# Latent cross-attention with residual, then a routed mixture-of-experts feed-forward layer

A Trainium2 kernel in raw Bass, and a series of changes to it. Each change is traced through the code, then its result is given.

A four-step software pipeline runs cross-attention, the second normalisation and the routing for 16 batches, and each normalised row, once routed, is scattered to four expert slots in `scatter_rows`. A second pipeline applies the two shared weight sets, and a third runs 80 expert tiles of 128 rows. In `expert_pipeline` each engine steps through the tiles with a fixed lag per stage: load, transpose, `up`, gate, hidden split into high and low halves, `transpose_hidden`, `down`, and a scaled copy that is accumulated into `sums`. Two-deep buffers and PSUM banks alternate with the tile's parity. Counting semaphores order the engines; those in `RS` are split over four ring slots and preset by 16 according to `LAG`, so that one register `r` serves every `RS` wait of the tensor engine in a loop iteration.

## The kernel

This version passes the check below. Parts that the changes do not touch are left out, as marked.

~~~python
from contextlib import ExitStack
import numpy as np
import concourse.bass as bass
from concourse import mybir
ALU = mybir.AluOpType
ACT = mybir.ActivationFunctionType
AX = mybir.AxisListType
F32 = mybir.dt.float32
F16 = mybir.dt.float16
I32 = mybir.dt.int32
U32 = mybir.dt.uint32
P = 128
B = 16
T = 256
L = 64
NE = 16
NU = NE + 2
NF = 176
FC = NF // 2
NG = 4
TOPG = 2
TOPK = 4
EPS = 1e-5
WS = 64.0
REGION = B * P + P
NT = (B * P * TOPK + NE * (P - 1)) // P + 1
NT += -NT % 4
SLOTS = NE * REGION
UP1 = 2 * NF
W13 = 2 * 2 * UP1
W2 = 2 * 2 * T
WU = W13 + W2
ROW32 = T + NE + 1
ROW = 2 * ROW32
TOKENS = B * P
COLS = {}
_at = 0
for _n, _w in (("ident", P), ("mean", P), ("lower", NG * NG), ("rank", TOPK * NE), ("carry", 4 * NE),
               ("base", NE), ("token", B), ("pad", 1), ("tau", NT), ("half", NE), ("gamma", 2 * L), ("beta", 2 * L), ("gb", 2 * L),
               ("thw", L), ("phw", L), ("gw", L), ("wg", 2 * NE), ("outw", P), ("outb", 1), ("thb", 1), ("phb", 1)):
    COLS[_n] = (_at, _at + _w)
    _at += _w
NCOLS = _at
def build(nc, x, ctx_in, params, halves, w13_in, w2_in, out):
    scatter_rows = nc.dram_tensor("slot_rows", (SLOTS + P, ROW32), F32, kind="Internal").ap()
    sums = [nc.dram_tensor(f"sums{j}", (TOKENS + P, T), F32, kind="Internal").ap() for j in range(2)]
    with ExitStack() as stack:
        def sb(name, shape, dt=F32):
            return stack.enter_context(nc.sbuf_tensor(name, shape, dt))
        def sem(name):
            return stack.enter_context(nc.semaphore(name))
        def span(at, n):
            return slice(at, at + n) if isinstance(at, int) else bass.ds(at, n)
        def wait(eng, s, n):
            if not isinstance(n, int) or n > 0:
                eng.wait_ge(s, n)
        def own_wait(eng):
            eng.nop(nofuse=True)
        par = sb("par", [P, NCOLS])
        hal = sb("hal", [P, 3 * P], F16)
        ident16, tri16, ones16 = hal[:, 0:P], hal[:, P:2 * P], hal[:, 2 * P:3 * P]
        def c(name, rows=P):
            a, b = COLS[name]
            return par[0:rows, a:b]
# ... lines 65 to 100 left out
        Q = 4
# ... lines 102 to 145 left out
        hT = sb("hT", [FC, 2, 4 * P], F16)
        m = NT * NE
        ind, indc = ctx_all[0:1, 0:m], ctx_all[0:1, m:2 * m]
        RING = 4
        META = NE + 1
        _at = [0]
        def reuse(n):
            _at[0] += n
            assert _at[0] <= B * T
            return ctx_all[:, _at[0] - n:_at[0]]
        meta = reuse(NT * META)
        xg32 = reuse(RING * ROW32)
        xg = xg32.bitcast(F16).rearrange("p (j c) -> p j c", j=RING)
        xg32 = xg32.rearrange("p (j c) -> p j c", j=RING)
        xT = reuse(2 * 2 * P).bitcast(F16).rearrange("p (j c) -> p j c", j=2)
        y_sb = reuse(2 * T).rearrange("p (j c) -> p j c", j=2)
        part = xT_all[:, :].bitcast(F32).rearrange("p (j b t) -> p j b t", j=2, t=T)
        idx = sb("idx", [P, 2], U32)
        bank = [stack.enter_context(nc.psum_tensor(f"bank{i}", [P, 512], F32)) for i in range(8)]
        TP, GP, SP_, PT, TS, HO, XB, LB = [b[:, :] for b in bank]
        XB16 = XB.bitcast(F16)[:, 0:4 * P]
        par_in, ctx_in_s, wst_in0, wst_in1 = sem("par_in"), sem("ctx_loaded"), sem("wst_in0"), sem("wst_in1")
        x_in = [sem(f"x_in{i}") for i in range(4)]
        wst_in = [wst_in0, wst_in1]
        names = ("stat_done aggr_done r1_eps r1_done wg_hi wg_lo base_set xn_ready xc_ready tp_mm thph_ready g_mm g_ready s_mm max_ready "
                 "p_ready pt_mm pt_ready rs_ready t_mm tx_ready ts_done ta_done tmv_ready st_mm gmv_done vneg_ready "
                 "v_done trs_ready hc_done hpre_ready ht_mm hr_ready o_mm xr_ready st2_done mv2_ready v2_done "
                 "r2_ready xn2_ready hi_ready lo_ready xt_mm xt_ready l_mm lg_ready wh_ready wl_ready "
                 "route_z route_e route_v sel_ready pre_mm pre_read slot_ready scattered zero_set counts_ready "
                 "table_v table_ready tails_in gathered_all out_written acc_v sums_zero meta_set idx_set hidden_used").split()
        S = {n: sem(n) for n in names}
        part_in = [sem(f"part_in{n}") for n in range(2)]
        acc_done = sem("acc_done")
        FFN = "xt_mm xt_ready up_mm silu_ready h_ready hhi_ready hlo_ready ht_mm hT_ready dn_mm y_ready".split()
        SH = {n: sem(f"sh_{n}") for n in FFN}
        EX = {n: sem(f"ex_{n}") for n in FFN}
        LAG = {"xg_in": 0, "xt_ready": 1, "hlo_ready": 2, "hT_ready": 3}
        RS = {n: [sem(f"ex_{n}{m}") for m in range(RING)] for n in LAG}
        def ring_count(name, t, rel=None):
            if isinstance(t, int):
                return 16 * (t // RING + 1) + (16 if t % RING >= RING - LAG[name] else 0)
            m = rel % RING
            return 4 * (t - m) + 16 + (16 if m >= RING - LAG[name] else 0)
        y_out = [sem("y_out0"), sem("y_out1")]
        FIRST, LAST = 4, 16
        STEPS = B + 2
        def pipeline(eng, step):
            for s in range(FIRST):
                step(s, s)
            with eng.Fori(FIRST, LAST - 3, 4) as i:
                for v in range(4):
                    step(i + v, v)
            for s in range(LAST, STEPS):
                step(s, s % 4)
        def does(s, lag):
            return not isinstance(s, int) or 0 <= s - lag < B
        def routes(s, v):
            return v == 1 and (not isinstance(s, int) or s >= 5)
        def expert_pipeline(eng, step, lags=3):
            for s in range(RING):
                step(s, s, None)
            with eng.Fori(RING, NT - RING + 1, RING) as i:
                r = eng.snap(4 * i + 16)
                for v in range(RING):
                    step(i + v, v, r)
            for s in range(NT, NT + lags):
                step(s, s % RING, None)
        def has(s, lag):
            return not isinstance(s, int) or 0 <= s - lag < NT
        def shared_pipeline(eng, step):
            for u in range(2):
                step(0, u)
            with eng.Fori(1, B) as b:
                for u in range(2):
                    step(b, u)
            for u in range(2):
                step(B, u)
        def shared(n, lag):
            return not isinstance(n, int) or 0 <= n - lag < 2 * B
        U, H, Y = [TP, GP], [SP_, PT], [TS, HO]
        X16 = [b.bitcast(F16)[:, 0:4 * P] for b in (XB, LB)]
        H16 = [h.bitcast(F16)[0:FC, 0:4 * P] for h in H]
        block = stack.enter_context(nc.Block())
        @block.sync
        def _(sp):
            sp.dma_start(par[:, :], params).then_inc(par_in, 16)
            sp.dma_start(hal[:, :], halves).then_inc(par_in, 16)
            xv = x.rearrange("b p t -> p b t")
            cv = ctx_in.rearrange("b p t -> p b t")
            x3 = x_all[:, :].rearrange("p (b t) -> p b t", t=T)
            c3 = ctx_all[:, :].rearrange("p (b t) -> p b t", t=T)
            for n in range(4):
                sp.dma_start(x3[:, 4 * n:4 * n + 4, :], xv[:, 4 * n:4 * n + 4, :]).then_inc(x_in[n], 16)
            sp.dma_start(c3, cv).then_inc(ctx_in_s, 16)
            def load_weights(e, j):
                wait(sp, S["wl_ready"], e - 1)
                sp.dma_start(wst13[:, j, :], w13_in[span(e, 1), :, :].rearrange("a p f -> (a p) f")).then_inc(wst_in[j], 16)
                sp.dma_start(wst2[:, j, :], w2_in[span(e, 1), :, :].rearrange("a p f -> (a p) f")).then_inc(wst_in[j], 16)
            for e in range(2):
                load_weights(e, e)
            with sp.Fori(2, NU - 1, 2) as e:
                load_weights(e, 0)
                load_weights(e + 1, 1)
            sp.wait_ge(S["zero_set"], 1)
            for j in range(2):
                sp.dma_start(sums[j].rearrange("(b p) t -> p b t", p=P),
                             zero_sum[:, :].unsqueeze(1).broadcast_to([P, B + 1, T])).then_inc(S["sums_zero"], 16)
            sp.dma_start(scatter_rows[SLOTS:SLOTS + P, :], pad_rows[:, :]).then_inc(S["tails_in"], 16)
            sp.wait_ge(S["counts_ready"], 1)
            with sp.Fori(0, NE) as e:
                n = sp.value_load(cnt_i[0:1, span(e, 1)], min_val=0, max_val=TOKENS)
                sp.dma_start(scatter_rows[bass.ds(e * REGION + n, P), :], pad_rows[:, :]).then_inc(S["tails_in"], 16)
            sp.wait_ge(S["tails_in"], 16 * (NE + 1))
            sp.wait_ge(S["scattered"], 16 * B * TOPK)
            sp.wait_ge(S["table_ready"], 1)
            def load_tile(t, v):
                if not isinstance(t, int) or t >= RING:
                    sp.wait_ge(RS["xt_ready"][v], ring_count("xt_ready", t - RING, v))
                r = sp.value_load(row_i[0:1, span(t, 1)], min_val=0, max_val=SLOTS)
                sp.dma_start(xg32[:, v, :], scatter_rows[bass.ds(r, P), :]).then_inc(RS["xg_in"][v], 16)
            for t in range(RING):
                load_tile(t, t)
            with sp.Fori(RING, NT - RING + 1, RING) as t:
                for v in range(RING):
                    load_tile(t + v, v)
            for j in range(2):
                sp.wait_ge(y_out[j], 8 * NT)
            sv = [a[0:TOKENS, :].rearrange("(b p) t -> p b t", p=P) for a in sums]
            ov = out.rearrange("b p t -> p b t")
            CB = 4
            for n in range(B // CB):
                for j in range(2):
                    if n >= 2:
                        sp.wait_ge(acc_done, n - 1)
                    sp.dma_start(part[:, j, CB * (n % 2):CB * (n % 2) + CB, :], sv[j][:, CB * n:CB * n + CB, :]).then_inc(part_in[n % 2], 16)
            for n in range(B // CB):
                sp.wait_ge(acc_done, n + 1)
                sp.dma_start(ov[:, CB * n:CB * n + CB, :],
                             x_all[:, CB * n * T:CB * (n + 1) * T].rearrange("p (b t) -> p b t", t=T)).then_inc(S["out_written"], 16)
            sp.wait_ge(S["out_written"], 16 * B // CB)
        @block.scalar
        def _(act):
            A = nc.scalar.activation
            act.wait_ge(par_in, 32)
            def weights_high(s, v):
                j = v % 2
                act.wait_ge(wst_in[j], 16 * s + 32 - 16 * j)
                A(w[:, span(s * WU, 2 * UP1)], wst13[:, j, :], ACT.Copy, scale=WS)
                A(w[0:FC, span(s * WU + W13, 2 * T)], wst2[:, j, :], ACT.Copy, scale=WS).then_inc(S["wh_ready"], 1)
            def theta_phi(b, j):
                act.wait_ge(S["tp_mm"], b + 1)
                wait(act, S["s_mm"], b - 1)
                A(th[:, j, :], TP[0:L, 0:T], ACT.Identity, bias=c("thb", L))
                A(ph[:, j, :], TP[0:L, T:2 * T], ACT.Identity, bias=c("phb", L)).then_inc(S["thph_ready"], 1)
            def exps(b, j):
                act.wait_ge(S["max_ready"], b + 1)
                wait(act, S["pt_mm"], b - 1)
                wait(act, S["rs_ready"], b - 1)
                for h in range(2):
                    i = A(p_sb[:, j, h * T:(h + 1) * T], SP_[:, h * T:(h + 1) * T], ACT.Exp,
                          bias=nmax[:, j, h:h + 1], accum_out=psums[:, j, h:h + 1])
                i.then_inc(S["p_ready"], 1)
            def copy_pT(b, j):
                act.wait_ge(S["pt_mm"], b + 1)
                wait(act, S["t_mm"], b - 1)
                A(pT[:, j, :], PT, ACT.Copy).then_inc(S["pt_ready"], 1)
            def relu(b, j):
                act.wait_ge(S["ht_mm"], b + 1)
                wait(act, S["o_mm"], b - 1)
                A(hr[:, j, :], HO[0:L, 0:T], ACT.Relu).then_inc(S["hr_ready"], 1)
            def high(b, j):
                act.wait_ge(S["xn2_ready"], b + 1)
                A(rows_all[:, span(b * ROW, T)], xn2[:, j, :], ACT.Copy).then_inc(S["hi_ready"], 1)
            def step(s, v):
                if does(s, 0):
                    theta_phi(s, v % 2)
                if does(s, 2):
                    high(s - 2, v % 2)
                if does(s, 0):
                    exps(s, v % 2)
                if does(s, 1):
                    relu(s - 1, (v + 1) % 2)
                if does(s, 0):
                    copy_pT(s, v % 2)
                weights_high(s, v)
                if routes(s, v):
                    act.wait_ge(S["route_z"], s - 1)
                    A(qe[:, :], qz[:, :], ACT.Exp).then_inc(S["route_e"], 4)
            pipeline(act, step)
            def gate(G, n, j):
                act.wait_ge(G["up_mm"], n + 1)
                A(silu[:, j, :], U[j][:, 0:NF], ACT.Silu, scale=1 / WS).then_inc(G["silu_ready"], 1)
            def hidden_high(G, n, j):
                act.wait_ge(G["h_ready"], n + 1)
                wait(act, G["ht_mm"], n - 1)
                A(hh[:, j, 0:NF], hid[:, j, :], ACT.Copy).then_inc(G["hhi_ready"], 1)
            def sstep(b, u):
                n = 2 * b + u
                if shared(n, 0):
                    gate(SH, n, u)
                    hidden_high(SH, n, u)
            shared_pipeline(act, sstep)
            def estep(s, v, r):
                k = (v + 1) % 2
                if has(s, 1):
                    gate(EX, s - 1, k)
                if has(s, 3):
                    t = s - 3
                    e = act.value_load(exp_e[0:1, span(t, 1)], min_val=0, max_val=NE - 1)
                    act.wait_ge(EX["dn_mm"], t + 1)
                    wait(act, y_out[k], 8 * (t - k))
                    A(y_sb[:, k, :], Y[k][:, 0:T], ACT.Copy, scale=meta[:, span(t * META + e, 1)]).then_inc(EX["y_ready"], 1)
                if has(s, 1):
                    hidden_high(EX, s - 1, k)
            expert_pipeline(act, estep)
        @block.tensor
        def _(pe):
            mm, tr = nc.tensor.matmul, nc.tensor.transpose
            ident = c("ident")
            pe.wait_ge(par_in, 32)
            pe.wait_ge(ctx_in_s, 16)
            def project(b, j):
                wait(pe, S["thph_ready"], b)
                mm(TP[0:L, 0:T], c("thw"), ctx_all[:, span(b * T, T)], start=True, stop=True)
                pe.wait_ge(S["xn_ready"], b + 1)
                mm(TP[0:L, T:2 * T], c("phw"), xn[:, j, :], start=True, stop=True).then_inc(S["tp_mm"], 1)
                wait(pe, S["g_ready"], b)
                for h in range(2):
                    i = mm(GP[:, h * L:(h + 1) * L], xn[:, j, h * P:(h + 1) * P], c("gw"), start=True, stop=True)
                i.then_inc(S["g_mm"], 1)
            def scores(b, j):
                pe.wait_ge(S["thph_ready"], b + 1)
                wait(pe, S["p_ready"], b)
                for h in range(2):
                    i = mm(SP_[:, h * T:(h + 1) * T], th[:, j, h * P:(h + 1) * P], ph[:, j, :], start=True, stop=True)
                i.then_inc(S["s_mm"], 1)
            def transpose_p(b, j):
                pe.wait_ge(S["p_ready"], b + 1)
                wait(pe, S["pt_ready"], b)
                for h in range(2):
                    for k in range(2):
                        i = tr(PT[:, k * T + h * P:k * T + h * P + P], p_sb[:, j, h * T + k * P:h * T + k * P + P], ident)
                i.then_inc(S["pt_mm"], 1)
# ... lines 389 to 397 left out
            def mean_all(b, j):
                pe.wait_ge(S["tmv_ready"], b + 1)
                mm(TS[:, 2 * L:2 * L + 2], c("mean"), tmv[:, j, :], start=True, stop=True).then_inc(S["st_mm"], 1)
            def transpose_h(b, j):
                pe.wait_ge(S["hpre_ready"], b + 1)
                wait(pe, S["xr_ready"], b)
                own_wait(pe)
                for h in range(2):
                    i = tr(HO[0:L, h * P:(h + 1) * P], hpre[:, j, h * L:(h + 1) * L], ident)
                i.then_inc(S["ht_mm"], 1)
            def project_out(b, j):
                pe.wait_ge(S["hr_ready"], b + 1)
                mm(HO[:, T:2 * T], c("outw", L), hr[:, j, :], start=True, stop=True).then_inc(S["o_mm"], 1)
            def transpose_rows(b):
                pe.wait_ge(S["lo_ready"], b + 1)
                wait(pe, S["xt_ready"], b)
                for k in range(4):
                    i = tr(XB16[:, k * P:(k + 1) * P], rows_all[:, span(b * ROW + k * P, P)], ident16)
                i.then_inc(S["xt_mm"], 1)
            def router(b, u):
                pe.wait_ge(S["xt_ready"], b + 1)
                wait(pe, S["lg_ready"], b)
                if u == 0 and (not isinstance(b, int) or b > 0):
# ... lines 421 to 426 left out
            def count(s):
# ... lines 428 to 435 left out
                i.then_inc(S["pre_mm"], 4)
            def step(s, v):
                j, k = v % 2, (v + 1) % 2
                if does(s, 0):
                    project(s, j)
                if does(s, 1):
                    attend(s - 1, k)
                if does(s, 2):
                    transpose_rows(s - 2)
                if does(s, 0):
                    scores(s, j)
                if does(s, 1):
                    mean_all(s - 1, k)
                if does(s, 2):
                    if not isinstance(s, int) or s == 2:
                        pe.wait_ge(S["wg_lo"], 1)
                    router(s - 2, (v + 2) % 4)
                if does(s, 1):
                    transpose_h(s - 1, k)
                if does(s, 0):
                    transpose_p(s, j)
                if does(s, 1):
                    project_out(s - 1, k)
                if routes(s, v):
                    count(s)
            pipeline(pe, step)
            def up(done, j, xt, wcol):
                for k in range(2):
                    for wpart, part in ((0, 0), (0, 1), (1, 0)):
                        i = mm(U[j][:, 0:UP1], xt(2 * part + k), w[:, span(wcol + (2 * wpart + k) * UP1, UP1)],
                               start=k == 0 and (wpart, part) == (0, 0), stop=k == 1 and wpart == 1)
                i.then_inc(done, 1)
            def transpose_hidden(done, j):
                for k in range(4):
                    i = tr(H16[j][:, k * P:(k + 1) * P], hh[:, j, k * FC:(k + 1) * FC], ident16)
                i.then_inc(done, 1)
            def down(done, j, y, wcol, start, stop):
                for k in range(2):
                    for wpart, part in ((0, 0), (0, 1), (1, 0)):
                        i = mm(y[:, 0:T], hT[:, j, (2 * part + k) * P:(2 * part + k + 1) * P],
                               w[0:FC, span(wcol + W13 + (2 * wpart + k) * T, T)],
                               start=start and k == 0 and (wpart, part) == (0, 0), stop=stop and k == 1 and wpart == 1)
                i.then_inc(done, 1)
            pe.wait_ge(S["wl_ready"], NU)
            for n in ("thph_ready", "g_ready", "p_ready", "pt_ready", "gmv_done", "xr_ready", "xt_ready", "pre_read"):
                pe.wait_ge(S[n], B)
            def sstep(b, u):
                n = 2 * b + u
                if shared(n, 0):
                    wait(pe, SH["h_ready"], n - 1)
                    up(SH["up_mm"], u, lambda k: xT_all[:, span((b * 4 + k) * P, P)], (NE + u) * WU)
                if shared(n, 1):
                    pe.wait_ge(SH["hlo_ready"], n)
                    wait(pe, SH["hT_ready"], n - 2)
                    transpose_hidden(SH["ht_mm"], 1 - u)
                if shared(n, 2):
                    if u == 0:
                        wait(pe, SH["y_ready"], b - 1)
                    pe.wait_ge(SH["hT_ready"], n - 1)
                    down(SH["dn_mm"], u, Y[0], (NE + u) * WU, start=u == 0, stop=u == 1)
            shared_pipeline(pe, sstep)
            pe.wait_ge(S["table_ready"], 1)
            pe.wait_ge(SH["y_ready"], B)
            def estep(s, v, r):
                k = (v + 1) % 2
                def ready(name, lag):
                    t = s - lag
                    pe.wait_ge(RS[name][(v - lag) % RING], ring_count(name, t) if r is None else r)
                if has(s, 3):
                    e = pe.value_load(exp_i[0:1, span(s - 3, 1)], min_val=0, max_val=(NE - 1) * WU)
                    ready("hT_ready", 3)
                    down(EX["dn_mm"], k, Y[k], e, start=True, stop=True)
                if has(s, 0):
                    ready("xg_in", 0)
                    for q in range(4):
                        i = tr(X16[v % 2][:, q * P:(q + 1) * P], xg[:, v, q * P:(q + 1) * P], ident16)
                    i.then_inc(EX["xt_mm"], 1)
                if has(s, 1):
                    e = pe.value_load(exp_i[0:1, span(s - 1, 1)], min_val=0, max_val=(NE - 1) * WU)
                    ready("xt_ready", 1)
                    up(EX["up_mm"], k, lambda q: xT[:, k, q * P:(q + 1) * P], e)
                if has(s, 2):
                    ready("hlo_ready", 2)
                    transpose_hidden(EX["ht_mm"], v % 2)
            expert_pipeline(pe, estep)
        @block.vector
        def _(dve):
            V = nc.vector
            rows3d = rows32[:, :].rearrange("p (b c) -> p b c", c=ROW32)
            rows3 = lambda a, n: a[:, :].rearrange("p (q e) -> p q e", e=n)
            for b in range(B):
                if b % 4 == 0:
                    dve.wait_ge(x_in[b // 4], 16)
                V.bn_stats(st1[:, b, :], x_all[:, b * T:(b + 1) * T]).then_inc(S["stat_done"], 1)
            for b in range(B):
                dve.wait_ge(S["stat_done"], b + 1)
                V.bn_aggr(mv1[:, b, :], st1[:, b, :]).then_inc(S["aggr_done"], 1)
            dve.wait_ge(par_in, 32)
            for name, lag in LAG.items():
                for m in range(RING - lag, RING):
                    dve.sem_inc(RS[name][m], 16)
            V.memset(pad_rows[:, :], 0.0).then_inc(S["meta_set"], 1)
            V.memset(zero_sum[:, :], 0.0)
            V.tensor_copy(rows3d[:, :, ROW32 - 1:ROW32], c("token").unsqueeze(2))
            dve.wait_ge(S["meta_set"], 1)
            V.tensor_copy(pad_rows[:, ROW32 - 1:ROW32], c("pad")).then_inc(S["zero_set"], 1)
            V.tensor_scalar(wg16[:, :, 0:NE], c("wg").rearrange("p (k e) -> p k e", e=NE), WS, None, ALU.mult).then_inc(S["wg_hi"], 1)
            V.tensor_copy(base[:, :], c("base")).then_inc(S["base_set"], 1)
            dve.wait_ge(S["wg_hi"], 1)
# ... lines 545 to 547 left out
            def normalise(b, j):
                wait(dve, S["g_mm"], b - 1)
                V.tensor_scalar(xn[:, j, :], x_all[:, span(b * T, T)], mv1[:, span(b, 1), 0:1].rearrange("p a c -> p (a c)"),
                                r1[:, span(b, 1)], ALU.subtract, ALU.mult).then_inc(S["xn_ready"], 1)
            def values(b, j):
                dve.wait_ge(S["g_mm"], b + 1)
                wait(dve, S["t_mm"], b - 1)
                V.tensor_tensor(g_sb[:, j, :], GP[:, 0:2 * L], c("gb"), ALU.add).then_inc(S["g_ready"], 1)
            def row_max(b, j):
                dve.wait_ge(S["s_mm"], b + 1)
                wait(dve, S["p_ready"], b - 1)
                V.tensor_reduce(nmax[:, j, :], SP_.rearrange("p (h t) -> p h t", h=2), AX.X, ALU.max, negate=True).then_inc(S["max_ready"], 1)
            def latent(b, j):
                dve.wait_ge(S["p_ready"], b + 1)
# ... lines 562 to 574 left out
            def latent_norm(b, j):
                dve.wait_ge(S["st_mm"], b + 1)
                V.tensor_copy(gmv[:, j, :], TS[:, 2 * L:2 * L + 2]).then_inc(S["gmv_done"], 1)
                dve.wait_ge(S["gmv_done"], b + 1)
                wait(dve, S["trs_ready"], b - 1)
                V.scalar_tensor_tensor(vneg[:, j:j + 1], gmv[:, j, 0:1], gmv[:, j, 0:1], gmv[:, j, 1:2],
                                       ALU.mult, ALU.subtract).then_inc(S["vneg_ready"], 1)
                V.scalar_tensor_tensor(hc[:, j, :], tx[:, j, :], gmv[:, j, 0:1], c("gamma"), ALU.subtract, ALU.mult).then_inc(S["hc_done"], 1)
            def latent_out(b, j):
                dve.wait_ge(S["hc_done"], b + 1)
                dve.wait_ge(S["trs_ready"], b + 1)
                wait(dve, S["ht_mm"], b - 1)
                V.scalar_tensor_tensor(hpre[:, j, :], hc[:, j, :], trs[:, j:j + 1], c("beta"), ALU.mult, ALU.add).then_inc(S["hpre_ready"], 1)
            def residual(b, j):
                dve.wait_ge(S["o_mm"], b + 1)
                dve.wait_ge(S["xc_ready"], b + 1)
                xs = x_all[:, span(b * T, T)]
                V.scalar_tensor_tensor(xs, HO[:, T:2 * T], c("outb"), xs, ALU.add, ALU.add).then_inc(S["xr_ready"], 1)
            def stats2(b, j):
                dve.wait_ge(S["xr_ready"], b + 1)
                own_wait(dve)
                V.bn_stats(st2[:, j, :], x_all[:, span(b * T, T)]).then_inc(S["st2_done"], 1)
                dve.wait_ge(S["st2_done"], b + 1)
                wait(dve, S["r2_ready"], b - 1)
                own_wait(dve)
                V.bn_aggr(mv2[:, j, :], st2[:, j, :]).then_inc(S["mv2_ready"], 1)
            def normalise2(b, j):
                dve.wait_ge(S["r2_ready"], b + 1)
                wait(dve, S["hi_ready"], b - 1)
                V.tensor_scalar(xn2[:, j, :], x_all[:, span(b * T, T)], mv2[:, j, 0:1], r2[:, j:j + 1],
                                ALU.subtract, ALU.mult).then_inc(S["xn2_ready"], 1)
            def low(b, j):
                dve.wait_ge(S["hi_ready"], b + 1)
                V.tensor_tensor(rows_all[:, span(b * ROW + T, T)], xn2[:, j, :], rows_all[:, span(b * ROW, T)],
                                ALU.subtract).then_inc(S["lo_ready"], 1)
            def copy_xT(b):
                dve.wait_ge(S["xt_mm"], b + 1)
                V.tensor_copy(xT_all[:, span(b * 4 * P, 4 * P)], XB16).then_inc(S["xt_ready"], 1)
            def logits(b, u):
                dve.wait_ge(S["l_mm"], b + 1)
                V.tensor_scalar(lg[:, u * NE:(u + 1) * NE], LB[:, u * NE:(u + 1) * NE], 1 / WS, None, ALU.mult).then_inc(S["lg_ready"], 1)
            def weights_low(s, v):
                j = v % 2
                dve.wait_ge(S["wh_ready"], s + 1)
                V.scalar_tensor_tensor(w[:, span(s * WU + 2 * UP1, 2 * UP1)], wst13[:, j, :], WS,
                                       w[:, span(s * WU, 2 * UP1)], ALU.mult, ALU.subtract)
                V.scalar_tensor_tensor(w[0:FC, span(s * WU + W13 + 2 * T, 2 * T)], wst2[:, j, :], WS,
                                       w[0:FC, span(s * WU + W13, 2 * T)], ALU.mult, ALU.subtract).then_inc(S["wl_ready"], 1)
            RV = 28
            def route(s):
                r0 = (s - 5) * (RV // 4)
                def after(n):
                    dve.wait_ge(S["route_v"], r0 + n)
                def bc(a, n):
                    return a.unsqueeze(2).broadcast_to([P, a.shape[1], n])
# ... lines 630 to 679 left out
                after(16)
                V.tensor_scalar(sel16[:, :], sel[:, :], 2.0, None, ALU.is_ge).then_inc(S["sel_ready"], 4)
                V.tensor_scalar(sel[:, :], sel[:, :], 2.0, None, ALU.is_ge).then_inc(S["route_v"], 1)
                after(17)
                V.tensor_tensor_scan(cum[:, :], c("carry"), sel[:, :], 0.0, ALU.mult, ALU.add).then_inc(S["route_v"], 1)
# ... lines 685 to 704 left out
                V.tensor_copy(slot_k[:, span(col, Q * TOPK)], slot_f[:, span(col, Q * TOPK)]).then_inc(S["slot_ready"], 4)
            def step(s, v):
                j, k = v % 2, (v + 1) % 2
                if does(s, 0):
                    normalise(s, j)
                if does(s, 2):
                    normalise2(s - 2, j)
                if does(s, 1):
                    latent(s - 1, k)
                if does(s, 0):
                    values(s, j)
                if does(s, 2):
                    low(s - 2, j)
                if does(s, 0):
                    row_max(s, j)
                if does(s, 1):
                    latent_norm(s - 1, k)
                if does(s, 2):
                    copy_xT(s - 2)
                if does(s, 1):
                    latent_out(s - 1, k)
                weights_low(s, v)
                if does(s, 2):
                    logits(s - 2, (v + 2) % 4)
                if does(s, 1):
                    residual(s - 1, k)
                    stats2(s - 1, k)
                if routes(s, v):
                    route(s)
            pipeline(dve, step)
            tv = [0]
            def link(i):
                tv[0] += 1
                i.then_inc(S["table_v"], 1)
                dve.wait_ge(S["table_v"], tv[0])
# ... lines 740 to 755 left out
            link(V.tensor_tensor(trow[:, :], c("tau", 1), tst0[:, :], ALU.subtract))
            link(V.tensor_scalar(trow[:, :], trow[:, :], float(P), None, ALU.mult))
            link(V.tensor_scalar(tval[:, :], te[:, :], float(NE), None, ALU.is_lt))
            link(V.tensor_tensor(trow[:, :], trow[:, :], tval[:, :], ALU.mult))
            link(V.scalar_tensor_tensor(trow[:, :], te[:, :], float(REGION), trow[:, :], ALU.mult, ALU.add))
            link(V.tensor_tensor(te[:, :], te[:, :], tval[:, :], ALU.mult))
            link(V.tensor_copy(row_i[:, :], trow[:, :]))
            V.tensor_copy(exp_e[:, :], te[:, :])
            V.tensor_scalar(exp_i[:, :], te[:, :], float(WU), None, ALU.mult).then_inc(S["table_ready"], 1)
            def hidden(G, n, j):
                dve.wait_ge(G["silu_ready"], n + 1)
                V.scalar_tensor_tensor(hid[:, j, :], U[j][:, NF:UP1], 1 / WS, silu[:, j, :], ALU.mult, ALU.mult).then_inc(G["h_ready"], 1)
            def hidden_low(G, n, j, done, by):
                dve.wait_ge(G["hhi_ready"], n + 1)
                V.tensor_tensor(hh[:, j, NF:2 * NF], hid[:, j, :], hh[:, j, 0:NF], ALU.subtract).then_inc(done, by)
            def copy_hT(G, n, j, done, by):
                dve.wait_ge(G["ht_mm"], n + 1)
                wait(dve, G["dn_mm"], n - 1)
                V.tensor_copy(hT[:, j, :], H16[j]).then_inc(done, by)
            def sstep(b, u):
                n = 2 * b + u
                if shared(n, 0):
                    hidden(SH, n, u)
                if shared(n, 1):
                    copy_hT(SH, n - 1, 1 - u, SH["hT_ready"], 1)
                if shared(n, 0):
                    hidden_low(SH, n, u, SH["hlo_ready"], 1)
                if u == 1 and shared(n, 2):
                    dve.wait_ge(SH["dn_mm"], n - 1)
                    xs = x_all[:, span((b - 1) * T, T)]
                    V.scalar_tensor_tensor(xs, Y[0][:, 0:T], 1 / WS, xs, ALU.mult, ALU.add).then_inc(SH["y_ready"], 1)
            shared_pipeline(dve, sstep)
            def estep(s, v, r):
                k = (v + 1) % 2
                if has(s, 0):
                    dve.wait_ge(EX["xt_mm"], s + 1)
                    V.tensor_copy(meta[:, span(s * META, META)], xg32[:, v, T:ROW32])
                    wait(dve, EX["up_mm"], s - 1)
                    V.tensor_copy(xT[:, v % 2, :], X16[v % 2]).then_inc(RS["xt_ready"][v], 16)
                if has(s, 1):
                    hidden(EX, s - 1, k)
                if has(s, 2):
                    copy_hT(EX, s - 2, v % 2, RS["hT_ready"][(v - 2) % RING], 16)
                if has(s, 1):
                    hidden_low(EX, s - 1, k, RS["hlo_ready"][(v - 1) % RING], 16)
            expert_pipeline(dve, estep)
            CB = 4
            for n in range(B // CB):
                dve.wait_ge(part_in[n % 2], 32 * (n // 2 + 1))
                xs = x_all[:, CB * n * T:CB * (n + 1) * T]
                pj = [part[:, j, CB * (n % 2):CB * (n % 2) + CB, :].rearrange("p b t -> p (b t)") for j in range(2)]
                V.scalar_tensor_tensor(xs, pj[0], 1 / WS, xs, ALU.mult, ALU.add).then_inc(S["acc_v"], 1)
                dve.wait_ge(S["acc_v"], n + 1)
                V.scalar_tensor_tensor(xs, pj[1], 1 / WS, xs, ALU.mult, ALU.add).then_inc(acc_done, 1)
        @block.gpsimd
        def _(pool):
            G = nc.gpsimd
            pool.wait_ge(par_in, 32)
            pool.wait_ge(S["aggr_done"], B)
            G.tensor_scalar(r1[:, :], mv1[:, :, 1:2].rearrange("p b c -> p (b c)"), EPS, None, ALU.add).then_inc(S["r1_eps"], 1)
            pool.wait_ge(S["r1_eps"], 1)
            G.tensor_tensor(r1[:, :], r1[:, :], c("half"), ALU.pow).then_inc(S["r1_done"], 1)
            pool.wait_ge(ctx_in_s, 16)
            half = c("half")[:, 0:1]
            for s in range(STEPS + 1):
                if does(s, 0):
                    b = s
                    pool.wait_ge(S["xn_ready"], b + 1)
                    xs = x_all[:, b * T:(b + 1) * T]
                    G.tensor_tensor(xs, xs, ctx_all[:, b * T:(b + 1) * T], ALU.add).then_inc(S["xc_ready"], 1)
                if does(s, 1):
                    b = s - 1
                    j = b % 2
                    pool.wait_ge(S["vneg_ready"], b + 1)
                    wait(pool, S["hpre_ready"], b - 1)
                    G.tensor_scalar(vpos[:, j:j + 1], vneg[:, j:j + 1], -1.0, EPS, ALU.mult, ALU.add).then_inc(S["v_done"], 1)
                    pool.wait_ge(S["v_done"], b + 1)
                    G.tensor_tensor(trs[:, j:j + 1], vpos[:, j:j + 1], half, ALU.pow).then_inc(S["trs_ready"], 1)
                    pool.wait_ge(S["mv2_ready"], b + 1)
                    wait(pool, S["xn2_ready"], b - 1)
                    G.tensor_scalar(v2[:, j:j + 1], mv2[:, j, 1:2], EPS, None, ALU.add).then_inc(S["v2_done"], 1)
                    pool.wait_ge(S["v2_done"], b + 1)
                    G.tensor_tensor(r2[:, j:j + 1], v2[:, j:j + 1], half, ALU.pow).then_inc(S["r2_ready"], 1)
                if s >= 6:
                    b = s - 6
                    if b % 4 == 0:
                        pool.wait_ge(S["slot_ready"], b + 4)
                    for k in range(TOPK):
                        G.indirect_dma_start(scatter_rows, bass.IndirectOffsetOnAxis(ap=slot_k[:, b * TOPK + k:b * TOPK + k + 1], axis=0),
                                             rows32[:, b * ROW32:(b + 1) * ROW32], None).then_inc(S["scattered"], 16)
            for b in range(STEPS + 1 - 6, B):
                if b % 4 == 0:
                    pool.wait_ge(S["slot_ready"], b + 4)
                for k in range(TOPK):
                    G.indirect_dma_start(scatter_rows, bass.IndirectOffsetOnAxis(ap=slot_k[:, b * TOPK + k:b * TOPK + k + 1], axis=0),
                                         rows32[:, b * ROW32:(b + 1) * ROW32], None).then_inc(S["scattered"], 16)
            pool.wait_ge(S["sums_zero"], 32)
            def add_tile(t, j):
                pool.wait_ge(EX["y_ready"], t + 1)
                wait(pool, y_out[j], 8 * (t - j))
                G.tensor_copy(idx[:, j:j + 1], meta[:, span(t * META + NE, 1)]).then_inc(S["idx_set"], 1)
                pool.wait_ge(S["idx_set"], t + 1)
                own_wait(pool)
                G.indirect_dma_start(sums[j], bass.IndirectOffsetOnAxis(ap=idx[:, j:j + 1], axis=0),
                                     y_sb[:, j, :], None, compute_op=ALU.add).then_inc(y_out[j], 16)
            with pool.Fori(0, NT - 1, 2) as t:
                add_tile(t, 0)
                add_tile(t + 1, 1)
def constants():
    k = np.arange(P)
    tile = lambda a: np.broadcast_to(np.asarray(a, np.float32).reshape(1, -1), (P, np.asarray(a).size))
    g = np.arange(NG)
    return {
        "ident": np.eye(P, dtype=np.float32),
        "mean": np.full((P, P), 1.0 / P, np.float32),
        "lower": tile(g[None, :] < g[:, None]),
        "rank": tile(np.repeat(np.arange(1, TOPK + 1), NE)),
        "carry": tile(np.tile(np.arange(NE) > 0, 4)),
        "base": tile(np.arange(NE) * REGION),
        "token": (k[:, None] + P * np.arange(B)[None, :]).astype(np.float32),
        "pad": (TOKENS + k[:, None]).astype(np.float32),
        "tau": tile(np.arange(NT)),
        "half": np.full((P, NE), -0.5, np.float32),
    }, np.concatenate([np.eye(P), k[:, None] < k[None, :], np.ones((P, P))], 1).astype(np.float16)
def kernel(x, ctx_2048, L0_xattn_theta_w, L0_xattn_theta_b, L0_xattn_phi_w, L0_xattn_phi_b, L0_xattn_g_w,
           L0_xattn_g_b, L0_xattn_ln_gamma, L0_xattn_ln_beta, L0_xattn_out_w, L0_xattn_out_b, L0_ffn_Wg,
           L0_ffn_W1, L0_ffn_W3, L0_ffn_W2, L0_ffn_Ws1, L0_ffn_Ws3, L0_ffn_Ws2):
    import concourse.bacc as bacc
    from concourse.bass_utils import run_bass_kernel_spmd
    f = lambda a: np.asarray(a)
    consts, halves = constants()
    def rows(a):
        full = np.zeros((P, a.shape[1]), np.float32)
        full[:a.shape[0]] = a
        return full
    latent = lambda a: f(a).T.reshape(2, P, L).transpose(1, 0, 2).reshape(P, 2 * L)
    consts.update({
        "gamma": latent(L0_xattn_ln_gamma), "beta": latent(L0_xattn_ln_beta),
        "gb": np.broadcast_to(np.tile(f(L0_xattn_g_b), 2), (P, 2 * L)),
# ... lines 895 to 910 left out
    args = [nc.dram_tensor(n, a.shape, mybir.dt.from_np(a.dtype), kind="ExternalInput").ap() for n, a in arrays.items()]
    out = nc.dram_tensor("out_dram", (B, P, T), F32, kind="ExternalOutput").ap()
# ... lines 913 to 916 left out
~~~

## The check

Each version is built for the chip and then run in the instruction-level simulator with its race detector on. The run must end, and the outputs must be finite and agree with the reference within bounds. A version can fail by a data race (a PSUM bank conflict among them), a semaphore race, a deadlock, NaN or inf, wrong values, a read of memory that it has not written, or a refusal by the build. The simulator fills memory that was never written with NaN and refuses most reads of bytes that still belong to an earlier tile.

## Change 1, to the kernel above

~~~diff
--- before.py
+++ after.py
@@ -179,7 +179,7 @@
         FFN = "xt_mm xt_ready up_mm silu_ready h_ready hhi_ready hlo_ready ht_mm hT_ready dn_mm y_ready".split()
         SH = {n: sem(f"sh_{n}") for n in FFN}
         EX = {n: sem(f"ex_{n}") for n in FFN}
-        LAG = {"xg_in": 0, "xt_ready": 1, "hlo_ready": 2, "hT_ready": 3}
+        LAG = {"xg_in": 0, "xt_ready": 1, "hlo_ready": 3, "hT_ready": 3}
         RS = {n: [sem(f"ex_{n}{m}") for m in range(RING)] for n in LAG}
         def ring_count(name, t, rel=None):
             if isinstance(t, int):
@@ -349,14 +349,14 @@
                 k = (v + 1) % 2
                 if has(s, 1):
                     gate(EX, s - 1, k)
+                if has(s, 1):
+                    hidden_high(EX, s - 1, k)
                 if has(s, 3):
                     t = s - 3
                     e = act.value_load(exp_e[0:1, span(t, 1)], min_val=0, max_val=NE - 1)
                     act.wait_ge(EX["dn_mm"], t + 1)
                     wait(act, y_out[k], 8 * (t - k))
                     A(y_sb[:, k, :], Y[k][:, 0:T], ACT.Copy, scale=meta[:, span(t * META + e, 1)]).then_inc(EX["y_ready"], 1)
-                if has(s, 1):
-                    hidden_high(EX, s - 1, k)
             expert_pipeline(act, estep)
         @block.tensor
         def _(pe):
@@ -502,21 +502,21 @@
                     t = s - lag
                     pe.wait_ge(RS[name][(v - lag) % RING], ring_count(name, t) if r is None else r)
                 if has(s, 3):
-                    e = pe.value_load(exp_i[0:1, span(s - 3, 1)], min_val=0, max_val=(NE - 1) * WU)
-                    ready("hT_ready", 3)
-                    down(EX["dn_mm"], k, Y[k], e, start=True, stop=True)
+                    ready("hlo_ready", 3)
+                    transpose_hidden(EX["ht_mm"], k)
+                if has(s, 1):
+                    e = pe.value_load(exp_i[0:1, span(s - 1, 1)], min_val=0, max_val=(NE - 1) * WU)
+                    ready("xt_ready", 1)
+                    up(EX["up_mm"], k, lambda q: xT[:, k, q * P:(q + 1) * P], e)
                 if has(s, 0):
                     ready("xg_in", 0)
                     for q in range(4):
                         i = tr(X16[v % 2][:, q * P:(q + 1) * P], xg[:, v, q * P:(q + 1) * P], ident16)
                     i.then_inc(EX["xt_mm"], 1)
-                if has(s, 1):
-                    e = pe.value_load(exp_i[0:1, span(s - 1, 1)], min_val=0, max_val=(NE - 1) * WU)
-                    ready("xt_ready", 1)
-                    up(EX["up_mm"], k, lambda q: xT[:, k, q * P:(q + 1) * P], e)
-                if has(s, 2):
-                    ready("hlo_ready", 2)
-                    transpose_hidden(EX["ht_mm"], v % 2)
+                if has(s, 3):
+                    e = pe.value_load(exp_i[0:1, span(s - 3, 1)], min_val=0, max_val=(NE - 1) * WU)
+                    ready("hT_ready", 3)
+                    down(EX["dn_mm"], k, Y[k], e, start=True, stop=True)
             expert_pipeline(pe, estep)
         @block.vector
         def _(dve):
@@ -787,15 +787,15 @@
             shared_pipeline(dve, sstep)
             def estep(s, v, r):
                 k = (v + 1) % 2
+                if has(s, 3):
+                    copy_hT(EX, s - 3, k, RS["hT_ready"][(v - 3) % RING], 16)
+                if has(s, 1):
+                    hidden(EX, s - 1, k)
                 if has(s, 0):
                     dve.wait_ge(EX["xt_mm"], s + 1)
-                    V.tensor_copy(meta[:, span(s * META, META)], xg32[:, v, T:ROW32])
                     wait(dve, EX["up_mm"], s - 1)
-                    V.tensor_copy(xT[:, v % 2, :], X16[v % 2]).then_inc(RS["xt_ready"][v], 16)
-                if has(s, 1):
-                    hidden(EX, s - 1, k)
-                if has(s, 2):
-                    copy_hT(EX, s - 2, v % 2, RS["hT_ready"][(v - 2) % RING], 16)
+                    V.tensor_copy(xT[:, v % 2, :], X16[v % 2])
+                    V.tensor_copy(meta[:, span(s * META, META)], xg32[:, v, T:ROW32]).then_inc(RS["xt_ready"][v], 16)
                 if has(s, 1):
                     hidden_low(EX, s - 1, k, RS["hlo_ready"][(v - 1) % RING], 16)
             expert_pipeline(dve, estep)
@@ -858,7 +858,9 @@
                 own_wait(pool)
                 G.indirect_dma_start(sums[j], bass.IndirectOffsetOnAxis(ap=idx[:, j:j + 1], axis=0),
                                      y_sb[:, j, :], None, compute_op=ALU.add).then_inc(y_out[j], 16)
-            with pool.Fori(0, NT - 1, 2) as t:
+            for t in range(2):
+                add_tile(t, t)
+            with pool.Fori(2, NT - 1, 2) as t:
                 add_tile(t, 0)
                 add_tile(t + 1, 1)
 def constants():
~~~

The change reorders the expert loop on the scalar, tensor and vector engines, moving `transpose_hidden` and `copy_hT` to lag 3 with `hlo_ready` in `LAG`, and peels two `add_tile` calls. Two things are to be checked: whether every `down` into `Y[k]`, the last tiles' included, is ordered after the scalar engine's read of `Y[k]` two tiles earlier, and whether the `hlo_ready` ring counts match its new lag.

Scalar step `s` now issues `gate` and `hidden_high` for tile s - 1, then the copy of `Y[k]` for tile s - 3. `down` of tile t waits on `hT_ready`, raised by `copy_hT` in vector step t + 3, behind `hidden` of tile t + 1 in step t + 2. That `hidden` awaits `gate` of tile t + 1, which follows the copy of tile t - 2 in the scalar queue. With `NT` = 80 this serves t up to 78.

For t = 79 there is no tile 80. The last scalar event the vector engine awaits is `hidden_high` of tile 79 in step 80, and the copy of tile 77 is the next activation. `dn_mm >= 78` in `copy_hT` reports a matmul only. So `down` can write `Y[1]`, bank `HO`, during that read, which the Trainium skill's "PSUM — Partial Sum Buffer" names a collision.

The `hlo_ready` lag of 3 presets slots 1 to 3 with 16. Tile 1 at step 4 needs 16 + 16, tile 4 at step 7 needs 2 × 16, and `r` is 32. These counts match; the race is on `HO`.

Verdict: it fails with a data race.

Result: the version failed with a data race.

~~~text
PsumBankConflict: PSUM bank conflict (core 0): PE WRITE(bank5) and the earlier Activation READ(bank5) both use PSUM bank 5, partitions 0-31, and nothing orders them: the earlier instruction is Activation instruction #454 and engine PE is only synchronized with Activation instructions through #453. Two engines may not access one 2048-byte PSUM bank within the same 32-partition quadrant at the same time, reads included and whether or not their bytes overlap (here partitions 0-127 on Activation and 0-127 on PE): the bank is one single-ported RAM per partition and the hardware does not arbitrate. On trn2 the NEFF runs to completion and NRT reports TRAINIUM_NC_ERROR_TYPE_PSUM_COLLISION (NRT_EXEC_COMPLETED_WITH_ERR, code 1004), a colliding read can return corrupted data and a colliding Activation or DVE write is mostly dropped; measured for every pairing of a PE write, an Activation read or write and a DVE read or write in one block, clean across quadrants and across banks. Order the two with a semaphore wait, or put them on different banks. (neuron-cc's scheduler fences such pairs, in a pass concourse does not run; Tile serializes the accesses to each PSUM bank.)
[cut]
~~~

## Change 2, to the kernel above

~~~diff
--- before.py
+++ after.py
@@ -179,7 +179,7 @@
         FFN = "xt_mm xt_ready up_mm silu_ready h_ready hhi_ready hlo_ready ht_mm hT_ready dn_mm y_ready".split()
         SH = {n: sem(f"sh_{n}") for n in FFN}
         EX = {n: sem(f"ex_{n}") for n in FFN}
-        LAG = {"xg_in": 0, "xt_ready": 1, "hlo_ready": 2, "hT_ready": 3}
+        LAG = {"xg_in": 0, "xt_ready": 1, "hlo_ready": 3, "hT_ready": 3}
         RS = {n: [sem(f"ex_{n}{m}") for m in range(RING)] for n in LAG}
         def ring_count(name, t, rel=None):
             if isinstance(t, int):
@@ -202,9 +202,9 @@
         def routes(s, v):
             return v == 1 and (not isinstance(s, int) or s >= 5)
         def expert_pipeline(eng, step, lags=3):
-            for s in range(RING):
-                step(s, s, None)
-            with eng.Fori(RING, NT - RING + 1, RING) as i:
+            for s in range(2 * RING):
+                step(s, s % RING, None)
+            with eng.Fori(2 * RING, NT - RING + 1, RING) as i:
                 r = eng.snap(4 * i + 16)
                 for v in range(RING):
                     step(i + v, v, r)
@@ -213,9 +213,10 @@
         def has(s, lag):
             return not isinstance(s, int) or 0 <= s - lag < NT
         def shared_pipeline(eng, step):
-            for u in range(2):
-                step(0, u)
-            with eng.Fori(1, B) as b:
+            for b in range(2):
+                for u in range(2):
+                    step(b, u)
+            with eng.Fori(2, B) as b:
                 for u in range(2):
                     step(b, u)
             for u in range(2):
@@ -349,14 +350,14 @@
                 k = (v + 1) % 2
                 if has(s, 1):
                     gate(EX, s - 1, k)
+                if has(s, 1):
+                    hidden_high(EX, s - 1, k)
                 if has(s, 3):
                     t = s - 3
                     e = act.value_load(exp_e[0:1, span(t, 1)], min_val=0, max_val=NE - 1)
                     act.wait_ge(EX["dn_mm"], t + 1)
                     wait(act, y_out[k], 8 * (t - k))
                     A(y_sb[:, k, :], Y[k][:, 0:T], ACT.Copy, scale=meta[:, span(t * META + e, 1)]).then_inc(EX["y_ready"], 1)
-                if has(s, 1):
-                    hidden_high(EX, s - 1, k)
             expert_pipeline(act, estep)
         @block.tensor
         def _(pe):
@@ -502,21 +503,23 @@
                     t = s - lag
                     pe.wait_ge(RS[name][(v - lag) % RING], ring_count(name, t) if r is None else r)
                 if has(s, 3):
-                    e = pe.value_load(exp_i[0:1, span(s - 3, 1)], min_val=0, max_val=(NE - 1) * WU)
-                    ready("hT_ready", 3)
-                    down(EX["dn_mm"], k, Y[k], e, start=True, stop=True)
+                    ready("hlo_ready", 3)
+                    transpose_hidden(EX["ht_mm"], k)
+                if has(s, 1):
+                    e = pe.value_load(exp_i[0:1, span(s - 1, 1)], min_val=0, max_val=(NE - 1) * WU)
+                    ready("xt_ready", 1)
+                    up(EX["up_mm"], k, lambda q: xT[:, k, q * P:(q + 1) * P], e)
                 if has(s, 0):
                     ready("xg_in", 0)
                     for q in range(4):
                         i = tr(X16[v % 2][:, q * P:(q + 1) * P], xg[:, v, q * P:(q + 1) * P], ident16)
                     i.then_inc(EX["xt_mm"], 1)
-                if has(s, 1):
-                    e = pe.value_load(exp_i[0:1, span(s - 1, 1)], min_val=0, max_val=(NE - 1) * WU)
-                    ready("xt_ready", 1)
-                    up(EX["up_mm"], k, lambda q: xT[:, k, q * P:(q + 1) * P], e)
-                if has(s, 2):
-                    ready("hlo_ready", 2)
-                    transpose_hidden(EX["ht_mm"], v % 2)
+                if has(s, 3):
+                    e = pe.value_load(exp_i[0:1, span(s - 3, 1)], min_val=0, max_val=(NE - 1) * WU)
+                    ready("hT_ready", 3)
+                    if r is None and s >= NT:
+                        pe.wait_ge(EX["y_ready"], s - 4)
+                    down(EX["dn_mm"], k, Y[k], e, start=True, stop=True)
             expert_pipeline(pe, estep)
         @block.vector
         def _(dve):
@@ -787,15 +790,15 @@
             shared_pipeline(dve, sstep)
             def estep(s, v, r):
                 k = (v + 1) % 2
+                if has(s, 3):
+                    copy_hT(EX, s - 3, k, RS["hT_ready"][(v - 3) % RING], 16)
+                if has(s, 1):
+                    hidden(EX, s - 1, k)
                 if has(s, 0):
                     dve.wait_ge(EX["xt_mm"], s + 1)
-                    V.tensor_copy(meta[:, span(s * META, META)], xg32[:, v, T:ROW32])
                     wait(dve, EX["up_mm"], s - 1)
-                    V.tensor_copy(xT[:, v % 2, :], X16[v % 2]).then_inc(RS["xt_ready"][v], 16)
-                if has(s, 1):
-                    hidden(EX, s - 1, k)
-                if has(s, 2):
-                    copy_hT(EX, s - 2, v % 2, RS["hT_ready"][(v - 2) % RING], 16)
+                    V.tensor_copy(xT[:, v % 2, :], X16[v % 2])
+                    V.tensor_copy(meta[:, span(s * META, META)], xg32[:, v, T:ROW32]).then_inc(RS["xt_ready"][v], 16)
                 if has(s, 1):
                     hidden_low(EX, s - 1, k, RS["hlo_ready"][(v - 1) % RING], 16)
             expert_pipeline(dve, estep)
@@ -858,7 +861,9 @@
                 own_wait(pool)
                 G.indirect_dma_start(sums[j], bass.IndirectOffsetOnAxis(ap=idx[:, j:j + 1], axis=0),
                                      y_sb[:, j, :], None, compute_op=ALU.add).then_inc(y_out[j], 16)
-            with pool.Fori(0, NT - 1, 2) as t:
+            for t in range(2):
+                add_tile(t, t)
+            with pool.Fori(2, NT - 1, 2) as t:
                 add_tile(t, 0)
                 add_tile(t + 1, 1)
 def constants():
~~~

The change moves `transpose_hidden` and `copy_hT` to lag 3, reorders the expert steps on three engines, peels more loop iterations, and adds a `y_ready` wait before the tail's `down`. Two things are to be checked: whether each `down` into `Y[k]` follows the scalar engine's read of `Y[k]` two tiles earlier, in loop and tail, and whether the reordered waits between `estep` functions contain no cycle.

The copy from `Y[k]` of tile s - 3 closes scalar step `s`. `down` of tile t waits on `hT_ready`, raised by `copy_hT` in vector step t + 3, after `hidden` of tile t + 1, which awaited `gate` of tile t + 1. That gate stands behind the copy of tile t - 2, and the Trainium skill's "PSUM — Partial Sum Buffer" states that scalar and vector queues are strict FIFO. The chain reaches t = 78 of `NT` = 80. In the tail `pe.wait_ge(EX["y_ready"], s - 4)` asks for 76, 77 and 78, so `down` of tile 79 follows the copy of tile 77.

In step `s`, `transpose_hidden` needs `hlo_ready` from vector step s - 2, and `up` needs `xt_ready` from step s - 1. `copy_hT` needs that transpose and `down` of tile s - 5. `gate` needs `up`, `hidden` needs `gate`, `hidden_high` needs `hidden`, and `hidden_low` needs `hidden_high`. The `xT` copy needs transposes issued ahead of `down`; `down` needs `copy_hT`, and the `Y[k]` copy needs `down`. Every edge points forward, so no cycle closes.

Verdict: it passes the check.

Result: the version passed the check.

## Change 3, on top of change 2

~~~diff
--- before.py
+++ after.py
@@ -790,15 +790,15 @@
             shared_pipeline(dve, sstep)
             def estep(s, v, r):
                 k = (v + 1) % 2
-                if has(s, 3):
-                    copy_hT(EX, s - 3, k, RS["hT_ready"][(v - 3) % RING], 16)
+                if has(s, 0):
+                    dve.wait_ge(EX["xt_mm"], s + 1)
+                    V.tensor_copy(meta[:, span(s * META, META)], xg32[:, v, T:ROW32])
+                    wait(dve, EX["up_mm"], s - 1)
+                    V.tensor_copy(xT[:, v % 2, :], X16[v % 2]).then_inc(RS["xt_ready"][v], 16)
                 if has(s, 1):
                     hidden(EX, s - 1, k)
-                if has(s, 0):
-                    dve.wait_ge(EX["xt_mm"], s + 1)
-                    wait(dve, EX["up_mm"], s - 1)
-                    V.tensor_copy(xT[:, v % 2, :], X16[v % 2])
-                    V.tensor_copy(meta[:, span(s * META, META)], xg32[:, v, T:ROW32]).then_inc(RS["xt_ready"][v], 16)
+                if has(s, 2):
+                    copy_hT(EX, s - 2, v % 2, RS["hT_ready"][(v - 2) % RING], 16)
                 if has(s, 1):
                     hidden_low(EX, s - 1, k, RS["hlo_ready"][(v - 1) % RING], 16)
             expert_pipeline(dve, estep)
~~~

The change restores the vector engine's earlier `estep` order, with the `xT` copy first and `copy_hT` at lag 2, while the tensor engine keeps `transpose_hidden` at lag 3. Two things are to be checked: whether the vector engine's wait on `ht_mm` in `copy_hT` can always be met without work it has yet to issue, and whether `hT_ready` still orders `down` after the earlier read of `Y[k]`.

In vector step `s`, `copy_hT(EX, s - 2, ...)` waits for `ht_mm >= s - 1`. The matching `transpose_hidden` opens tensor step s + 1 and needs `hlo_ready` of tile s - 2, raised by `hidden_low` in vector step s - 1. Before it, tensor step `s` needs `xt_ready` of tile s - 1 and `hT_ready` of tile s - 3, both raised in vector step s - 1, and the load of tile `s`, released by `xt_ready` of tile s - 4. The second wait, `dn_mm >= s - 3`, is `down` of tile s - 4 in tensor step s - 1. All vector work behind these events precedes `copy_hT`, so the wait is always met.

`down` of tile t waits on `hT_ready` from `copy_hT` in vector step t + 2. In that step `hidden` of tile t + 1 comes earlier and has awaited `gate` of tile t + 1. The scalar FIFO holds that gate, of step t + 2, behind the `Y[k]` copy of tile t - 2, of step t + 1. This covers t up to 78. For t = 79, step 82 waits for `y_ready >= 78`, which counts the copy of tile 77.

Verdict: it passes the check.

Result: the version passed the check.

## Change 4, to the kernel above

~~~diff
--- before.py
+++ after.py
@@ -787,15 +787,15 @@
             shared_pipeline(dve, sstep)
             def estep(s, v, r):
                 k = (v + 1) % 2
+                if has(s, 3):
+                    copy_hT(EX, s - 3, k, RS["hT_ready"][(v - 3) % RING], 16)
+                if has(s, 1):
+                    hidden(EX, s - 1, k)
                 if has(s, 0):
                     dve.wait_ge(EX["xt_mm"], s + 1)
-                    V.tensor_copy(meta[:, span(s * META, META)], xg32[:, v, T:ROW32])
                     wait(dve, EX["up_mm"], s - 1)
-                    V.tensor_copy(xT[:, v % 2, :], X16[v % 2]).then_inc(RS["xt_ready"][v], 16)
-                if has(s, 1):
-                    hidden(EX, s - 1, k)
-                if has(s, 2):
-                    copy_hT(EX, s - 2, v % 2, RS["hT_ready"][(v - 2) % RING], 16)
+                    V.tensor_copy(xT[:, v % 2, :], X16[v % 2])
+                    V.tensor_copy(meta[:, span(s * META, META)], xg32[:, v, T:ROW32]).then_inc(RS["xt_ready"][v], 16)
                 if has(s, 1):
                     hidden_low(EX, s - 1, k, RS["hlo_ready"][(v - 1) % RING], 16)
             expert_pipeline(dve, estep)
~~~

The change reorders only the vector engine's `estep`: `copy_hT` moves to lag 3 and comes first, `hidden` precedes the `xT` copy, and `meta` is copied last with the `xt_ready` increment. Two things are to be checked: whether `copy_hT` at lag 3 and the tensor engine's `down` at lag 3 wait on each other without a cycle, and whether `H16` is read before `transpose_hidden` overwrites its bank.

Vector step `s` opens with `copy_hT` of tile s - 3, which waits for `ht_mm >= s - 2` and `dn_mm >= s - 4`. The tensor engine issues `transpose_hidden` for tile s - 3 at the end of step s - 1, on `hlo_ready` from vector step s - 2; `down` of tile s - 5 lies in step s - 2. `down` of tile s - 3 opens tensor step `s` and needs just this `copy_hT`. It then issues the input transposes and `up` of tile s - 1, whose `xt_ready` came in vector step s - 1. `hidden` needs the gate on that `up`, and the `xT` copy needs those transposes, so no wait points backward.

`transpose_hidden` of tile t writes `H16[t % 2]` in tensor step t + 2, and `copy_hT` reads it in vector step t + 3. The next writer of that bank is tile t + 2, in tensor step t + 4. Between them, in step t + 3, the tensor engine waits on `hT_ready` of tile t for `down`. The increment sits on the copy itself, so the read is complete before the bank is overwritten. `down` of tile 79 still follows the scalar copy of tile 77, since `hidden_low` of tile 79 awaited `hidden_high` of tile 79, which stands behind that copy in the scalar queue.

Verdict: it passes the check.

Result: the version passed the check.

## Change 5, on top of change 2

~~~diff
--- before.py
+++ after.py
@@ -24,7 +24,7 @@
 WS = 64.0
 REGION = B * P + P
 NT = (B * P * TOPK + NE * (P - 1)) // P + 1
-NT += -NT % 4
+NT += -NT % 8
 SLOTS = NE * REGION
 UP1 = 2 * NF
 W13 = 2 * 2 * UP1
@@ -204,9 +204,10 @@
         def expert_pipeline(eng, step, lags=3):
             for s in range(2 * RING):
                 step(s, s % RING, None)
-            with eng.Fori(2 * RING, NT - RING + 1, RING) as i:
-                r = eng.snap(4 * i + 16)
-                for v in range(RING):
+            with eng.Fori(2 * RING, NT - 2 * RING + 1, 2 * RING) as i:
+                for v in range(2 * RING):
+                    if v % RING == 0:
+                        r = eng.snap(4 * (i + v) + 16)
                     step(i + v, v, r)
             for s in range(NT, NT + lags):
                 step(s, s % RING, None)
@@ -347,6 +348,7 @@
                     hidden_high(SH, n, u)
             shared_pipeline(act, sstep)
             def estep(s, v, r):
+                v %= RING
                 k = (v + 1) % 2
                 if has(s, 1):
                     gate(EX, s - 1, k)
@@ -497,7 +499,9 @@
             shared_pipeline(pe, sstep)
             pe.wait_ge(S["table_ready"], 1)
             pe.wait_ge(SH["y_ready"], B)
-            def estep(s, v, r):
+            up_weights = {}
+            def estep(s, step_v, r):
+                v = step_v % RING
                 k = (v + 1) % 2
                 def ready(name, lag):
                     t = s - lag
@@ -507,6 +511,7 @@
                     transpose_hidden(EX["ht_mm"], k)
                 if has(s, 1):
                     e = pe.value_load(exp_i[0:1, span(s - 1, 1)], min_val=0, max_val=(NE - 1) * WU)
+                    up_weights[step_v] = e
                     ready("xt_ready", 1)
                     up(EX["up_mm"], k, lambda q: xT[:, k, q * P:(q + 1) * P], e)
                 if has(s, 0):
@@ -515,7 +520,10 @@
                         i = tr(X16[v % 2][:, q * P:(q + 1) * P], xg[:, v, q * P:(q + 1) * P], ident16)
                     i.then_inc(EX["xt_mm"], 1)
                 if has(s, 3):
-                    e = pe.value_load(exp_i[0:1, span(s - 3, 1)], min_val=0, max_val=(NE - 1) * WU)
+                    if r is not None and step_v >= 2:
+                        e = up_weights[step_v - 2]
+                    else:
+                        e = pe.value_load(exp_i[0:1, span(s - 3, 1)], min_val=0, max_val=(NE - 1) * WU)
                     ready("hT_ready", 3)
                     if r is None and s >= NT:
                         pe.wait_ge(EX["y_ready"], s - 4)
@@ -789,6 +797,7 @@
                     V.scalar_tensor_tensor(xs, Y[0][:, 0:T], 1 / WS, xs, ALU.mult, ALU.add).then_inc(SH["y_ready"], 1)
             shared_pipeline(dve, sstep)
             def estep(s, v, r):
+                v %= RING
                 k = (v + 1) % 2
                 if has(s, 3):
                     copy_hT(EX, s - 3, k, RS["hT_ready"][(v - 3) % RING], 16)
~~~

The change unrolls the expert loop to eight steps, rounds `NT` to a multiple of 8, and lets `down` reuse the weight offset that `up` loaded two steps earlier. Two things are to be checked: whether `up_weights[step_v - 2]` still holds the offset of the tile that `down` processes, and whether `r`, snapped twice per iteration, equals the ring counts that each group of four steps needs.

At `step_v` the tensor engine loads the offset of tile s - 1 and stores it in `up_weights[step_v]`. Two steps later `down` handles (s + 2) - 3 = s - 1, the same tile. The loop body runs `step_v` from 0 to 7 and reads the dictionary only from 2 on, so each key read was rewritten earlier in that body; entries left by peeled steps are replaced first. Steps 0 and 1 load for themselves. Each `pe.value_load` gives its own value, and `exp_i` is last written before `table_ready`, so `e` is the offset a fresh load would give.

`NT` is 10224 // 128 + 1 = 80, a multiple of 8, and `Fori(8, 73, 8)` covers steps 8 to 79. For i = 8, `r` is 48 at `v` = 0 and 64 at `v` = 4. `hT_ready` at step 8 means tile 5 in slot 1: 16 preset plus 2 × 16 is 48. Step 11 means tile 8 in slot 0: 3 × 16 is 48. Step 12 means tile 9: 16 + 48 is 64. Each later group of four adds 16 to both sides.

Verdict: it passes the check.

Result: the version passed the check.

## Change 6, on top of change 2

~~~diff
--- before.py
+++ after.py
@@ -202,9 +202,9 @@
         def routes(s, v):
             return v == 1 and (not isinstance(s, int) or s >= 5)
         def expert_pipeline(eng, step, lags=3):
-            for s in range(2 * RING):
-                step(s, s % RING, None)
-            with eng.Fori(2 * RING, NT - RING + 1, RING) as i:
+            for s in range(RING):
+                step(s, s, None)
+            with eng.Fori(RING, NT - RING + 1, RING) as i:
                 r = eng.snap(4 * i + 16)
                 for v in range(RING):
                     step(i + v, v, r)
@@ -213,10 +213,9 @@
         def has(s, lag):
             return not isinstance(s, int) or 0 <= s - lag < NT
         def shared_pipeline(eng, step):
-            for b in range(2):
-                for u in range(2):
-                    step(b, u)
-            with eng.Fori(2, B) as b:
+            for u in range(2):
+                step(0, u)
+            with eng.Fori(1, B) as b:
                 for u in range(2):
                     step(b, u)
             for u in range(2):
~~~

The change starts the `Fori` of `expert_pipeline` at `RING` and that of `shared_pipeline` at 1, so fewer steps are peeled before each loop. Two things are to be checked: whether each register-valued wait in the first loop iterations asks for the count that the peeled form required, and whether `r` matches the `RS` counts, initial `sem_inc` values included, from tile step `RING` on.

`wait` skips an integer count that is not positive and always issues a register count. At step 4, now in the loop, `copy_hT` of tile 1 asks `dn_mm >= 0` and the `Y[k]` copy of tile 1 asks `y_out[1] >= 8 * (1 - 1)`; both are met at once. `hidden_high` of tile 3 asks `ht_mm >= 2` and the `xT` copy asks `up_mm >= 3`, the numbers an integer step 4 gives. In `shared_pipeline`, b = 1 asks `y_ready >= 0` and `h_ready >= 1`. `has` and `shared` answer true for registers, which is right because s - 3 is at least 1 and n - 2 at least 0.

The first loop value is i = 4, so `r` = 32. `xg_in` of tile 4 in slot 0 needs 2 × 16. `xt_ready` of tile 3 in slot 3 needs 16 preset plus 16. `hlo_ready` and `hT_ready` of tile 1 in slot 1 need 16 preset plus 16, and of tile 4 at step 7, in unpreset slot 0, 2 × 16. All equal 32, and each pass adds 16 to both sides.

Verdict: it passes the check.

Result: the version passed the check.

## Change 7, on top of change 6

~~~diff
--- before.py
+++ after.py
@@ -789,15 +789,15 @@
             shared_pipeline(dve, sstep)
             def estep(s, v, r):
                 k = (v + 1) % 2
-                if has(s, 3):
-                    copy_hT(EX, s - 3, k, RS["hT_ready"][(v - 3) % RING], 16)
+                if has(s, 0):
+                    dve.wait_ge(EX["xt_mm"], s + 1)
+                    V.tensor_copy(meta[:, span(s * META, META)], xg32[:, v, T:ROW32])
+                    wait(dve, EX["up_mm"], s - 1)
+                    V.tensor_copy(xT[:, v % 2, :], X16[v % 2]).then_inc(RS["xt_ready"][v], 16)
                 if has(s, 1):
                     hidden(EX, s - 1, k)
-                if has(s, 0):
-                    dve.wait_ge(EX["xt_mm"], s + 1)
-                    wait(dve, EX["up_mm"], s - 1)
-                    V.tensor_copy(xT[:, v % 2, :], X16[v % 2])
-                    V.tensor_copy(meta[:, span(s * META, META)], xg32[:, v, T:ROW32]).then_inc(RS["xt_ready"][v], 16)
+                if has(s, 2):
+                    copy_hT(EX, s - 2, v % 2, RS["hT_ready"][(v - 2) % RING], 16)
                 if has(s, 1):
                     hidden_low(EX, s - 1, k, RS["hlo_ready"][(v - 1) % RING], 16)
             expert_pipeline(dve, estep)
~~~

The change puts the vector engine's `xT` and `meta` copies first in `estep` and moves `copy_hT` back to lag 2, with `transpose_hidden` still issued at lag 3. Two things are to be checked: whether the `ht_mm` that `copy_hT` awaits is reachable without a later vector instruction, and whether each `down` into `Y[k]` stays ordered after the scalar engine's read of that bank two tiles earlier.

In vector step 4, the first in the loop, `copy_hT` of tile 2 waits for `ht_mm >= 3`, the `transpose_hidden` that opens tensor step 5. That needs `hlo_ready` of tile 2, from vector step 3. Tensor step 4 before it needs `hlo_ready` of tile 1 from vector step 2, `xt_ready` of tile 3 and `hT_ready` of tile 1 from step 3, and the load of tile 4, released by `xt_ready` of tile 0. The other wait, `dn_mm >= 1`, is `down` of tile 0 in tensor step 3. Each later step shifts all of these by one, so no later vector instruction is needed.

`down` of tile t waits for `copy_hT` of tile t in vector step t + 2. Ahead of it in that step, `hidden` of tile t + 1 awaited `silu_ready >= t + 2`. The `gate` behind that count is in scalar step t + 2, and the FIFO places the `Y[k]` copy of tile t - 2, in step t + 1, before it. Tile 79 has no successor; there `pe.wait_ge(EX["y_ready"], s - 4)` at step 82 asks for 78 copies, which include tile 77.

Verdict: it passes the check.

Result: the version passed the check.

## Change 8, on top of change 6

~~~diff
--- before.py
+++ after.py
@@ -24,7 +24,7 @@
 WS = 64.0
 REGION = B * P + P
 NT = (B * P * TOPK + NE * (P - 1)) // P + 1
-NT += -NT % 4
+NT += -NT % 8
 SLOTS = NE * REGION
 UP1 = 2 * NF
 W13 = 2 * 2 * UP1
@@ -346,6 +346,7 @@
                     hidden_high(SH, n, u)
             shared_pipeline(act, sstep)
             def estep(s, v, r):
+                v %= RING
                 k = (v + 1) % 2
                 if has(s, 1):
                     gate(EX, s - 1, k)
@@ -496,7 +497,9 @@
             shared_pipeline(pe, sstep)
             pe.wait_ge(S["table_ready"], 1)
             pe.wait_ge(SH["y_ready"], B)
-            def estep(s, v, r):
+            up_weights = {}
+            def estep(s, step_v, r):
+                v = step_v % RING
                 k = (v + 1) % 2
                 def ready(name, lag):
                     t = s - lag
@@ -506,6 +509,7 @@
                     transpose_hidden(EX["ht_mm"], k)
                 if has(s, 1):
                     e = pe.value_load(exp_i[0:1, span(s - 1, 1)], min_val=0, max_val=(NE - 1) * WU)
+                    up_weights[step_v] = e
                     ready("xt_ready", 1)
                     up(EX["up_mm"], k, lambda q: xT[:, k, q * P:(q + 1) * P], e)
                 if has(s, 0):
@@ -514,7 +518,10 @@
                         i = tr(X16[v % 2][:, q * P:(q + 1) * P], xg[:, v, q * P:(q + 1) * P], ident16)
                     i.then_inc(EX["xt_mm"], 1)
                 if has(s, 3):
-                    e = pe.value_load(exp_i[0:1, span(s - 3, 1)], min_val=0, max_val=(NE - 1) * WU)
+                    if r is not None and step_v >= 2:
+                        e = up_weights[step_v - 2]
+                    else:
+                        e = pe.value_load(exp_i[0:1, span(s - 3, 1)], min_val=0, max_val=(NE - 1) * WU)
                     ready("hT_ready", 3)
                     if r is None and s >= NT:
                         pe.wait_ge(EX["y_ready"], s - 4)
@@ -788,6 +795,7 @@
                     V.scalar_tensor_tensor(xs, Y[0][:, 0:T], 1 / WS, xs, ALU.mult, ALU.add).then_inc(SH["y_ready"], 1)
             shared_pipeline(dve, sstep)
             def estep(s, v, r):
+                v %= RING
                 k = (v + 1) % 2
                 if has(s, 3):
                     copy_hT(EX, s - 3, k, RS["hT_ready"][(v - 3) % RING], 16)
~~~

The change keeps the weight offset loaded for `up` in `up_weights` for use by `down` two steps later inside the loop, and rounds `NT` to a multiple of 8. Two things are to be checked: whether the entry at `step_v - 2` is loaded in the same loop iteration for the tile that `down` handles, and whether its register keeps its value across the intervening `value_load` calls.

`NT` is 10224 // 128 + 1 = 80, already a multiple of 8, so the loop is `Fori(4, 77, 4)` and `step_v` runs from 0 to 3. At `step_v` = 0 the load for `up` is of tile i - 1; at `step_v` = 2, `down` handles i + 2 - 3 = i - 1. At 1 the load is of tile i, and at 3 `down` handles tile i. Both entries are assigned earlier in the same body, replacing any left by the peeled steps. At `step_v` 0 and 1, and wherever `r` is None, `down` performs its own load.

Between the load at 0 and its use at 2 stand four other calls: the `down` load of step 0, both loads of step 1 and the `up` load of step 2. Each call returns a separate value; rebinding the name `e` leaves the object in `up_weights` alone, and no printed line writes a register by name. Register allocation keeps a live value, just as `r`, snapped at the top, lives across every load of the body. `exp_i` is complete before `table_ready`, so the kept offset equals a reloaded one.

Verdict: it passes the check.

Result: the version passed the check.
